# A change to a kernel

A Trainium2 kernel in raw Bass. Each change is traced through the code before it is run; then its result is given, and at the end why.

## The inputs

From the reference program:

~~~python
kernel_name = 'mk_seq_preln_d4_jaxref_r8_3e2077'
~~~

The reference program's inputs, by name, type and shape:

~~~text
L0_attn_x: float32 [16, 256, 128]
L0_attn_WQ: float32 [128, 128]
L0_attn_WK: float32 [128, 128]
L0_attn_WV: float32 [128, 128]
L0_attn_WO: float32 [128, 128]
L0_ffn_Wr: float32 [128, 8]
L0_ffn_br: float32 [8]
L0_ffn_W1: float32 [8, 128, 512]
L0_ffn_b1: float32 [8, 512]
L0_ffn_W2: float32 [8, 512, 128]
L0_ffn_b2: float32 [8, 128]
L1_attn_Wq: float32 [128, 128]
L1_attn_Wk: float32 [128, 128]
L1_attn_Wv: float32 [128, 128]
L1_attn_Wo: float32 [128, 128]
L1_ffn_g1: float32 [128]
L1_ffn_g2: float32 [128]
L1_ffn_Wq: float32 [128, 128]
L1_ffn_Wkc: float32 [32, 128]
L1_ffn_Wvc: float32 [32, 128]
L1_ffn_Wo: float32 [128, 128]
L1_ffn_Wr: float32 [8, 128]
L1_ffn_expert_bias: float32 [8]
L1_ffn_sW1: float32 [128, 128]
L1_ffn_sW2: float32 [128, 128]
L1_ffn_sW3: float32 [128, 128]
L1_ffn_eW1: float32 [8, 128, 128]
L1_ffn_eW2: float32 [8, 128, 128]
L1_ffn_eW3: float32 [8, 128, 128]
L2_attn_wqkv: float32 [128, 384]
L2_attn_wo: float32 [128, 128]
L2_ffn_n1_w: float32 [128]
L2_ffn_qkv_w: float32 [384, 128]
L2_ffn_o_w: float32 [128, 128]
L2_ffn_n2_w: float32 [128]
L2_ffn_gate_w: float32 [8, 128]
L2_ffn_up_w: float32 [512, 128]
L2_ffn_down_w: float32 [128, 512]
L3_attn_w_qkv: float32 [384, 128]
L3_attn_b_qkv: float32 [384]
L3_attn_w_out: float32 [128, 128]
L3_attn_b_out: float32 [128]
L3_ffn_qweights: int32 [6, 128, 128]
L3_ffn_scales: float32 [6, 128, 8]
L3_ffn_biases: float32 [6, 128]
L3_ffn_lora_a: float32 [6, 32, 128]
L3_ffn_lora_b: float32 [6, 128, 32]
L3_ffn_ln_gamma: float32 [3, 128]
L3_ffn_ln_beta: float32 [3, 128]
~~~

## The kernel

This version passes the check below. Parts that the changes do not touch are left out, as marked.

~~~python
from contextlib import ExitStack
import numpy as np
import concourse.bass as bass
from concourse import mybir
ALU = mybir.AluOpType
ACT = mybir.ActivationFunctionType
F32 = mybir.dt.float32
F32R = mybir.dt.float32r
BF16 = mybir.dt.bfloat16
U32 = mybir.dt.uint32
I32 = mybir.dt.int32
AX = mybir.AxisListType
P = 128
BATCH, SEQ = 16, 256
PAIR = 2
TOK = PAIR * SEQ
TILES = TOK // P
PASSES = BATCH // PAIR
HEADS, HD = 16, 8
GROUPS, QUAD = 4, 32
HPG = HEADS // GROUPS
V1 = HD + 1
V2 = 2 * V1
EXPERTS = 8
# ... lines 25 to 27 left out
MQH, MQD = 4, 32
MV1 = MQD + 1
BANKS = 4
# ... lines 31 to 38 left out
STAGES = {
# ... lines 40 to 53 left out
    "causal2": [("g", 1)] + HEADED,
    "mlp": [("g", 1), ("router", EXPERTS), ("up", FF0), ("down", FF0)],
    "arccos": [("q", P), ("k", P), ("v", P), ("o", P), ("bq", 1), ("bk", 1), ("bv", P), ("bo", 1)],
# ... lines 57 to 62 stand in the diff
        first, names = at, {}
        for name, width in parts:
            names[name] = (at, width)
# ... lines 66 to 68 left out
class Turn:
    def __init__(self, register, shift):
        self.register, self.shift = register, shift
    def count(self, per_pass, more):
        fixed = self.shift * per_pass + more
        return fixed if self.register is None else self.register * per_pass + fixed
class Signal:
    def __init__(self, sem, counts, ahead=0):
        self.sem, self.base, self.total, self.ahead = sem, {}, 0, ahead
        for stage in sorted(counts, key=ORDER.index):
            self.base[stage] = self.total
            self.total += counts[stage]
    def at(self, turn, stage, n=1):
        return turn.count(self.total, self.ahead + self.base[stage] + n)
    def before(self, turn):
        return turn.count(self.total, self.ahead)
ORDER = ["load", "causal0", "moe0", "causal1", "mqa", "moe1", "linear", "causal2", "mlp",
         "arccos", "qlora", "block0_in", "block0", "block1_in", "block1", "block2_in", "block2"]
CAUSAL = ("causal0", "causal1", "causal2")
# ... lines 88 to 106 stand in the diff
RESID = ["load", "causal0", "moe0", "causal1", "mqa", "moe1", "linear", "causal2", "mlp", "arccos",
         "block0_in", "block0", "block1_in", "block1", "block2_in", "block2"]
MROUNDS = PAIR * 3
MSETS = MROUNDS * 2
ESETS = PAIR * HPG
TRIOS = (3, 3, 2)
CSETS = GROUPS * len(TRIOS)
HEADW = SEQ + P
QSETS = PAIR * 2
UNITS = PAIR * 2
# ... lines 117 to 146 stand in the diff
    for half in halves:
        for _ in half:
            pass
# ... lines 150 to 183 stand in the diff
        self.wbc = self.qk
        self.v18 = sb("v18", [P, TILES, HEADS, V2])
        self.v9 = self.v18[:, :, :, 0:V1]
        if self.front:
            self.rden = sb("rden", [P, PAIR, 2 * MQH])
# ... lines 189 to 206 stand in the diff
        self.part_hi = scratch[:, 6 * TOK:7 * TOK]
        self.parts = {s: [parts[:, j * TOK:(j + 1) * TOK] for j in range(HPG)] for s in HEADED_STAGES}
        self.parts["arccos"] = [] if self.front else [self.y[:], self.z[:], self.sq[:], self.cen[:]]
# ... lines 210 to 216 left out
        self.gate = scratch[:, 5 * TOK:7 * TOK].rearrange("p (s t) -> p s t", s=2)
        self.lg, self.pr, self.t8, self.wtok = (sb(n, [P, TILES, EXPERTS]) for n in ("lg", "pr", "t8", "wtok"))
# ... lines 219 to 225 stand in the diff
        self.resid = signal("resid", {r: 1 for r in RESID}, ahead=1)
        self.norm_mean = signal("norm_mean", {n: 1 for n in centred})
# ... lines 228 to 238 left out
        self.q_ready = signal("q_ready", {s: 2 for s in HEADED_STAGES + ("arccos",)} | {"mqa": 1})
        self.k_ready = signal("k_ready", {s: 2 for s in HEADED_STAGES + ("arccos",)} | {"mqa": 1})
        self.v_ready = signal("v_ready", {s: 1 for s in ATTENTION})
        self.max_ps = signal("max_ps", {s: MSETS for s in CAUSAL} | {"mqa": 2 * TILES})
        self.max_done = signal("max_done", {s: MSETS for s in CAUSAL} | {"mqa": 2 * TILES})
        self.max_pair = signal("max_pair", {s: 1 for s in CAUSAL + ("mqa",)})
        self.negm_high = signal("negm_high", {s: 1 for s in CAUSAL + ("mqa",)})
        self.negm_ps = signal("negm_ps", {s: 1 for s in CAUSAL + ("mqa",)})
        self.negm_ready = signal("negm_ready", {s: 1 for s in CAUSAL + ("mqa",)})
        self.score_ps = signal("score_ps", {s: CSETS for s in CAUSAL} | {"linear": 2 * ESETS, "mqa": QSETS, "arccos": 2 * UNITS})
# ... lines 249 to 295 left out
        return self.z if stage in ("mqa", "causal2") else self.x
def build(nc, x_dram, w_dram, qw_dram, out_dram):
    cols, width = columns()
    with ExitStack() as ctx:
        def sb(name, shape, dt=F32):
            return ctx.enter_context(nc.sbuf_tensor(name, shape, dt))
        def sem(name):
# ... lines 303 to 336 stand in the diff
            src, _, centred, _, _, gain = NORMS[n]
            yield
            if centred:
                yield
                pe.wait_ge(*source(h, turn, n))
                nc.tensor.matmul(h.ps[:, centre_bank(n), :], C("centre"), h.buf[src][:], start=True, stop=True)\
                    .then_inc(h.norm_mean.sem, 1)
# ... lines 344 to 350 stand in the diff
            src, _, centred, eps, _, _ = NORMS[n]
            yield
# ... lines 353 to 356 left out
            else:
                yield
                act.wait_ge(*source(h, turn, n))
                nc.scalar.activation(h.sq[:], h.buf[src][:], ACT.Square).then_inc(h.norm_sq.sem, 1)
# ... lines 361 to 364 left out
            if n in TWICE:
                nc.scalar.activation(h.cen[:], h.ps[:, 1, :], ACT.Ln, scale=RMS_SCALE, bias=C("eps56")).then_inc(h.norm_ln.sem, 1)
                nc.scalar.activation(h.sq[:], h.ps[:, 1, :], ACT.Ln, bias=C(eps)).then_inc(h.norm_ln.sem, 1)
# ... lines 368 to 370 left out
            else:
                nc.scalar.activation(h.sq[:], h.ps[:, 1, :], ACT.Ln, bias=C(eps)).then_inc(h.norm_ln.sem, 1)
# ... lines 373 to 375 left out
        def norm_dve(dve, h, turn, n):
            src, dst, centred, _, _, gain = NORMS[n]
            yield
# ... lines 379 to 389 stand in the diff
                centred_x = h.ps[:, centre_bank(n), :]
                nc.vector.scalar_tensor_tensor(out=h.buf[dst][:], in0=centred_x, scalar=W(gain, "g"), in1=h.cen[:],
# ... lines 392 to 395 left out
            elif centred:
                nc.vector.tensor_tensor(h.buf[dst][:], h.ps[:, centre_bank(n), :], h.sq[:], ALU.mult).then_inc(h.norm_out.sem, 1)
# ... lines 398 to 403 stand in the diff
            for t in range(TILES):
                last = nc.tensor.matmul(h.ps[:, bank, t * n:(t + 1) * n], h.xn[:, t * P:(t + 1) * P], w,
                                        start=True, stop=True)
# ... lines 407 to 413 stand in the diff
                    pe.wait_ge(h.norm_out.sem, h.norm_out.at(turn, s, 2))
                last = nc.tensor.matmul(h.ps[:, g, :], W(s, "q")[:, g * P:(g + 1) * P], h.xn[:], start=True, stop=True)
# ... lines 416 to 428 left out
        def high_act(act, ps, high, sign, done):
            nc.scalar.activation(high.bitcast(F32R), ps, ACT.Copy, scale=C(sign)).then_inc(done.sem, 1)
# ... lines 431 to 433 left out
        def headed_project_act(act, h, turn, s):
            for i, (ps_sig, sign, high) in enumerate(((h.q_ps, "q_sign", h.q_high), (h.k_ps, "k_sign", h.k_high))):
                yield
                for c in range(2):
                    two = slice(2 * c, 2 * c + 2)
                    yield
                    act.wait_ge(ps_sig.sem, ps_sig.at(turn, s, c + 1))
                    if s == "linear":
                        nc.scalar.activation(h.rect[:, two, :], h.ps[:, two, :], ACT.Relu).then_inc(h.rect_ready.sem, 1)
# ... lines 443 to 450 left out
            nc.scalar.activation(h.v18[:].rearrange("p t h (c d) -> p (t h) c d", c=2)[:, :, :, 0:HD],
                                 values.unsqueeze(2).broadcast_to([P, TILES * HEADS, 2, HD]), ACT.Copy).then_inc(h.v_ready.sem, 1)
# ... lines 453 to 458 left out
        def split_queries_dve(dve, h, turn, s, src):
            for c in range(2):
                two = slice(2 * c, 2 * c + 2)
# ... lines 462 to 464 left out
        def split_keys_dve(dve, h, turn, s, src):
            for c in range(2):
                two = slice(2 * c, 2 * c + 2)
# ... lines 468 to 470 left out
        def mset(m):
            b, part, js = m // 6, m // 2 % 3, slice(2 * (m % 2), 2 * (m % 2) + 2)
# ... lines 473 to 507 left out
        def max_dve(dve, h, turn, s):
            for m in range(MSETS):
                yield
                b, qt, keys, g0, ng, js = mset(m)
                yield
                dve.wait_ge(h.max_ps.sem, h.max_ps.at(turn, s, m + 1))
                into = max_columns(h, slice(2 * b + qt, 2 * b + qt + 1), 0)[:, 0, js, g0:g0 + ng]
                nc.vector.tensor_reduce(into, h.ps[:, js, :].rearrange("p j (g k) -> p j g k", k=keys),
                                        AX.X, ALU.max, negate=True).then_inc(h.max_done.sem, 1)
            yield from max_end_dve(dve, h, turn, s, MSETS)
# ... lines 518 to 526 left out
        def trio(e):
            g, i = e // len(TRIOS), e % len(TRIOS)
            first = sum(TRIOS[:i])
# ... lines 530 to 606 left out
        def linear_pv_pe(pe, h, turn, s, e):
# ... lines 608 to 616 left out
            for g in range(GROUPS):
                hd = HPG * g + j
                out = h.ps[rows(g, V2), 3, b * SEQ:(b + 1) * SEQ]
                first, second = h.v18[:, 2 * b, hd, :], h.v18[:, 2 * b + 1, hd, :]
# ... lines 621 to 676 left out
        def heads_out_pe(pe, h, turn, s):
            yield
            pe.wait_ge(h.part_ready.sem, h.part_ready.at(turn, s, UNITS if s == "arccos" else HPG))
            for bank, pick, done in ((1, "den", h.den_ps), (0, "dense", h.yT_ps)):
                for j in range(HPG):
                    if s == "arccos":
                        part, chosen = h.parts[s][j], C(pick)[:, j * P:(j + 1) * P]
                    else:
                        part, chosen = h.split_parts[:, j * TOK:(j + 1) * TOK], picks[pick][:, j * P:(j + 1) * P]
                    last = nc.tensor.matmul(h.ps[:, bank, :], chosen, part, start=(j == 0), stop=(j == HPG - 1))
                last.then_inc(done.sem, 1)
            yield
            pe.wait_ge(h.yT_ready.sem, h.yT_ready.at(turn, s))
            nc.tensor.matmul(h.ps[:, 1, :], W(s, "o"), h.xn[:], start=True, stop=True).then_inc(h.o_ps.sem, 1)
        def heads_out_act(act, h, turn, s):
# ... lines 692 to 696 left out
            if s == "linear":
                nc.scalar.activation(recip, h.ps[:, 1, :], ACT.Ln, bias=C("lin_eps")).then_inc(h.den_ln.sem, 1)
# ... lines 699 to 703 left out
        def heads_out_dve(dve, h, turn, s):
# ... lines 705 to 707 left out
            nc.vector.tensor_tensor(h.xn[:], h.ps[:, 0, :], h.recip[s], ALU.mult).then_inc(h.yT_ready.sem, 1)
            yield from residual_dve(dve, h, turn, s)
        def residual_dve(dve, h, turn, s):
# ... lines 711 to 713 left out
            if s == "arccos":
                nc.vector.scalar_tensor_tensor(out=r[:], in0=h.ps[:, 1, :], scalar=W(s, "bo"), in1=r[:],
                                               op0=ALU.add, op1=ALU.add).then_inc(h.resid.sem, 1)
            else:
                nc.vector.tensor_tensor(r[:], r[:], h.ps[:, 1, :], ALU.add).then_inc(h.resid.sem, 1)
# ... lines 719 to 761 left out
        def mqa_out_pe(pe, h, turn, s):
# ... lines 763 to 769 left out
            nc.tensor.matmul(h.ps[:, 1, :], W(s, "o"), h.xn[:], start=True, stop=True).then_inc(h.o_ps.sem, 1)
        def mqa_out_act(act, h, turn, s):
            yield
            act.wait_ge(h.yT_ps.sem, h.yT_ps.at(turn, s))
# ... lines 774 to 780 stand in the diff
            values_pe(h, 2, W(s, "v"), MQD)
            for m in range(TILES):
# ... lines 783 to 857 left out
        def mqa_dve(dve, h, turn, s):
# ... lines 859 to 871 left out
                yield
                yield from mqa_norm_dve(dve, h, turn, s, b)
# ... lines 874 to 880 stand in the diff
            values_pe(h, 2, W(s, "v"), P)
            yield
            for i, (bank, square) in enumerate(((3, h.sq), (0, h.cen))):
                yield
                pe.wait_ge(h.arc_sq.sem, h.arc_sq.at(turn, s, i + 1))
                nc.tensor.matmul(h.ps[:, bank, :], C("blk8"), square[:], start=True, stop=True).then_inc(h.arc_norm_ps.sem, 1)
# ... lines 887 to 938 left out
        def arccos_act(act, h, turn, s):
# ... lines 940 to 956 left out
            for i, (sign, high) in enumerate((("q_sign", h.q_high), ("k_sign", h.k_high))):
                yield
                for c in range(2):
                    two = slice(2 * c, 2 * c + 2)
# ... lines 961 to 965 left out
            for u in range(UNITS):
                cosines = h.cosines[:, u % 2, :]
# ... lines 968 to 980 left out
        def arccos_sums_dve(dve, h, turn, s, u):
            yield
            dve.wait_ge(h.arc_pass.sem, h.arc_pass.at(turn, s, ARC_STEPS * (u + 1)))
            for kt in range(2):
                nc.vector.tensor_reduce(
                    h.nsum[:, kt, :].rearrange("p (g2 j) -> p j g2", g2=2),
                    h.cosines[:, u % 2, kt * 4 * TOK:(kt + 1) * 4 * TOK].rearrange("p (j g2 q) -> p j g2 q", g2=2, q=SEQ),
                    AX.X, ALU.add).then_inc(h.nsum_step.sem, 1)
# ... lines 989 to 999 left out
        def arccos_dve(dve, h, turn, s):
            yield
            dve.wait_ge(h.v_ps.sem, h.v_ps.at(turn, s))
            nc.vector.tensor_tensor(h.v9[:, :, :, 0:HD].rearrange("p t h d -> p (t h) d"),
                                    h.ps[:, 2, :].rearrange("p (h d) -> p h d", d=HD),
                                    W(s, "bv").unsqueeze(1).broadcast_to([P, TILES, P])
                                    .rearrange("p t (h d) -> p t h d", d=HD), ALU.add).then_inc(h.v_ready.sem, 1)
# ... lines 1007 to 1039 left out
                if 0 < u <= UNITS:
                    yield
            yield from heads_out_dve(dve, h, turn, s)
# ... lines 1043 to 1049 stand in the diff
            last.then_inc(h.logits_ps.sem, 1)
            if s == "moe0":
                yield
# ... lines 1053 to 1075 left out
        def router_act(act, h, turn, s):
# ... lines 1077 to 1091 left out
            else:
                yield
                act.wait_ge(h.wbc_ps.sem, h.wbc_ps.at(turn, s))
                nc.scalar.activation(h.wbc[:, 0:BANKS, :], h.ps[:], ACT.Copy).then_inc(h.wbc_ready.sem, 1)
        def router_dve(dve, h, turn, s):
            n = 0
            def step(ins, then_max=False):
# ... lines 1099 to 1102 left out
                if then_max:
                    dve.sem_inc(wait_carrier)
# ... lines 1105 to 1126 left out
            first, second = t8[:, :, 0:1], t8[:, :, 1:2]
# ... lines 1128 to 1166 left out
        def moe0_pe(pe, h, turn, s):
            yield from router_pe(pe, h, turn, s)
            w1, w2 = W(s, "w1"), W(s, "w2")
            for f in range(FSETS + 1):
# ... lines 1171 to 1181 left out
                if f > 0:
                    e, part = (f - 1) // 2, (f - 1) % 2
# ... lines 1184 to 1204 left out
        def moe0_dve(dve, h, turn, s):
            yield from router_dve(dve, h, turn, s)
            for e in range(EXPERTS):
# ... lines 1208 to 1214 left out
                nc.vector.scalar_tensor_tensor(out=h.tmp, in0=h.ps[:, 2 + e % 2, :], scalar=W(s, "b2")[:, e:e + 1],
                                               in1=h.wbc[:, e, :], op0=ALU.add, op1=ALU.mult).then_inc(h.ffn_taken.sem, 1)
# ... lines 1217 to 1219 left out
                nc.vector.tensor_tensor(h.x[:], h.x[:], h.tmp, ALU.add).then_inc(done.sem, 1)
# ... lines 1221 to 1249 left out
        def moe1_dve(dve, h, turn, s):
            yield from router_dve(dve, h, turn, s)
            for e in range(EXPERTS + 2):
# ... lines 1253 to 1262 left out
                if e > 0:
# ... lines 1264 to 1273 left out
                    yield
                    dve.wait_ge(h.ffn_taken.sem, h.ffn_taken.at(turn, s, f + 1))
# ... lines 1276 to 1283 stand in the diff
                yield
                if f > 0:
# ... lines 1286 to 1308 left out
        def mlp_dve(dve, h, turn, s):
# ... lines 1310 to 1316 left out
            nc.vector.tensor_tensor(h.z[:], h.z[:], h.tmp, ALU.add).then_inc(h.ffn_added.sem, 1)
            yield
            dve.wait_ge(h.ffn_added.sem, h.ffn_added.at(turn, s))
            nc.vector.tensor_tensor(h.x[:], h.x[:], h.z[:], ALU.add).then_inc(h.resid.sem, 1)
        def block_pe(pe, h, turn, s):
            i = int(s[-1])
            yield
            if i == 0:
                yield
                pe.wait_ge(h.norm_out.sem, h.norm_out.at(turn, "qlora"))
            else:
                pe.wait_ge(h.resid.sem, h.resid.at(turn, f"block{i - 1}"))
# ... lines 1329 to 1335 left out
        def block_act(act, h, turn, s):
# ... lines 1337 to 1342 left out
            nc.scalar.activation(h.sq[:], h.xn[:], ACT.Gelu, scale=W("qlora", "gamma")[:, i:i + 1],
                                 bias=W("qlora", "beta")[:, i:i + 1]).then_inc(h.gelu_ready.sem, 1)
        def block_dve(dve, h, turn, s):
# ... lines 1346 to 1349 left out
            nc.vector.tensor_scalar(h.y[:], h.ps[:, 2, :], bias[:, 2 * i:2 * i + 1], None, ALU.add).then_inc(h.resid.sem, 1)
# ... lines 1351 to 1354 left out
            nc.vector.scalar_tensor_tensor(out=out[:], in0=h.ps[:, 3, :], scalar=bias[:, 2 * i + 1:2 * i + 2],
                                           in1=h.z[:], op0=ALU.add, op1=ALU.add).then_inc(done.sem, 1)
            if i == 2:
                yield
                dve.wait_ge(h.lin_sum.sem, h.lin_sum.at(turn, s))
                nc.vector.tensor_tensor(h.z[:], h.x[:], h.y[:], ALU.add).then_inc(h.resid.sem, 1)
# ... lines 1361 to 1364 left out
            in_table[0] = name
        def run(eng, runs, stage_of, before_back=None):
# ... lines 1367 to 1431 stand in the diff
            pe.wait_ge(consts_ready, CONSTS)
            run(pe, PE_RUNS, {"norm": norm_pe, "causal": headed_pe, "linear": headed_pe, "mqa": mqa_pe, "moe0": moe0_pe,
                     "moe1": moe1_pe, "mlp": mlp_pe, "arccos": arccos_pe, "block": block_pe}, lora_pe)
        @block.scalar
        def _(act):
            act.wait_ge(loaded["const"], 16)
            act.wait_ge(consts_ready, CONSTS)
            run(act, ACT_RUNS, {"norm": norm_act, "causal": headed_act, "linear": headed_act, "mqa": mqa_act, "moe0": moe0_act,
# ... lines 1440 to 1446 stand in the diff
            dve.wait_ge(loaded["lora"], 16)
# ... lines 1448 to 1454 stand in the diff
            dve.wait_ge(loaded["const"], 16)
            dve.wait_ge(loaded["masks"], 16)
            nc.vector.tensor_copy(ident_bf[:], C("ident")).then_inc(consts_ready, 1)
            nc.vector.tensor_copy(mask_q[:], W("masks", "mask_q")).then_inc(consts_ready, 1)
            nc.vector.tensor_copy(before_bf[:], W("masks", "before")).then_inc(consts_ready, 1)
            nc.vector.tensor_copy(max_rows[:], C("max_rows")).then_inc(consts_ready, 1)
# ... lines 1461 to 1468 stand in the diff
    p = np.arange(P)
    head, dim = p // HD, p % HD
# ... lines 1471 to 1473 left out
    den = np.zeros((P, HPG, P), np.float32)
    for first in (0, V1):
        den[QUAD * (head // HPG) + first + HD, head % HPG, p] = 1.0
    dense = np.zeros((P, HPG, P), np.float32)
    for first in (0, V1):
# ... lines 1479 to 1487 left out
    return {"ident": np.eye(P, dtype=np.float32), "blk8": (head[:, None] == head[None, :]).astype(np.float32),
# ... lines 1489 to 1494 left out
            "iota": np.tile(np.arange(EXPERTS, dtype=np.float32), (P, 1)), "eps5": col(1e-5), "eps6": col(1e-6), "eps56": col(1e-11),
            "half": col(0.5), "one": col(1.0), "ln1024": col(np.log(1024.0)), "lin_eps": col(LIN_EPS), "den": den.reshape(P, -1), "dense": dense.reshape(P, -1)}
def _quadrants(w, rows_first):
    heads = w.reshape(P, HPG, GROUPS, HD).transpose(0, 2, 1, 3) if rows_first else w.reshape(P, GROUPS, HPG, HD)
    return np.tile(heads[:, :, :, None, :], (1, 1, 1, QUAD // HD, 1)).reshape(P, GROUPS * P)
# ... lines 1500 to 1506 left out
def kernel(**inputs):
# ... lines 1508 to 1516 left out
    both = {n: np.concatenate([a[f"L1_ffn_e{n}"], a[f"L1_ffn_s{n}"][None]], 0) for n in ("W1", "W2", "W3")}
    parts = {
# ... lines 1519 to 1524 left out
        "mqa": {"g": a["L1_ffn_g1"][:, None], "q": a["L1_ffn_Wq"].T, "k": np.tile(a["L1_ffn_Wkc"].T, (1, MQH)),
# ... lines 1526 to 1545 left out
    args.append(nc.dram_tensor("out_dram", (P, BATCH * SEQ), F32, kind="ExternalOutput").ap())
# ... lines 1547 to 1550 left out
~~~

## The check

Each version is built for the chip and then run in the instruction-level simulator with its race detector on. The run must end, and the outputs must be finite and agree with the reference within bounds. A version can fail by a data race, a semaphore race, a deadlock, NaN or inf, wrong values, a read of memory that it has not written, or a refusal by the build. The simulator fills memory that was never written with NaN and refuses most reads of bytes that still belong to an earlier tile.

## Change 1, to the kernel above

~~~diff
--- before.py
+++ after.py
@@ -57,6 +57,8 @@
     "qlora": [("bias", 6), ("gamma", 3), ("beta", 3)],
 }
 ONCE = ("masks", "lora")
+LOADS = {"const": ("const",), "masks": ("masks",), "first": ("causal0",), "moe0": ("moe0",), "front": ("causal1", "mqa", "moe1"),
+         "lora": ("lora",), "back": ("qlora", "linear"), "late": ("causal2", "mlp", "arccos")}
 def columns():
     out, at = {}, 0
     for stage, parts in STAGES.items():
@@ -88,19 +90,19 @@
 HEADED_STAGES = ("causal0", "causal1", "linear", "causal2")
 ATTENTION = HEADED_STAGES + ("mqa", "arccos")
 NORMS = {
-    "causal0": ("x", "xn", True, "eps5", ("resid", "load"), None),
-    "moe0": ("x", "xn", True, "eps5", ("resid", "causal0"), None),
-    "causal1": ("x", "xn", True, "eps5", ("resid", "moe0"), None),
-    "mqa": ("x", "xn", True, "eps5", ("resid", "causal1"), "mqa"),
-    "moe1": ("z", "xn", False, "eps6", ("resid", "mqa"), "moe1"),
-    "linear": ("x", "xn", True, "eps5", ("handed", "moe1"), None),
-    "causal2": ("x", "xn", True, "eps5", ("resid", "linear"), "causal2"),
-    "mlp": ("z", "xn", False, "eps6", ("resid", "causal2"), "mlp"),
-    "arccos": ("x", "xn", True, "eps5", ("resid", "mlp"), None),
-    "qlora": ("x", "z", True, "eps5", ("resid", "arccos"), None),
-    "block0": ("y", "xn", True, "eps5", ("resid", "block0_in"), None),
-    "block1": ("y", "xn", True, "eps5", ("resid", "block1_in"), None),
-    "block2": ("y", "xn", True, "eps5", ("resid", "block2_in"), None),
+    "causal0": ("x", "xn", True, "eps5", "load", None),
+    "moe0": ("x", "xn", True, "eps5", "causal0", None),
+    "causal1": ("x", "xn", True, "eps5", "moe0", None),
+    "mqa": ("x", "xn", True, "eps5", "causal1", "mqa"),
+    "moe1": ("z", "xn", False, "eps6", "mqa", "moe1"),
+    "linear": ("x", "xn", True, "eps5", "load", None),
+    "causal2": ("x", "xn", True, "eps5", "linear", "causal2"),
+    "mlp": ("z", "xn", False, "eps6", "causal2", "mlp"),
+    "arccos": ("x", "xn", True, "eps5", "mlp", None),
+    "qlora": ("x", "z", True, "eps5", "arccos", None),
+    "block0": ("y", "xn", True, "eps5", "block0_in", None),
+    "block1": ("y", "xn", True, "eps5", "block1_in", None),
+    "block2": ("y", "xn", True, "eps5", "block2_in", None),
 }
 TWICE = ("mqa", "causal2")
 RMS_SCALE = 1.0 + 1e-6
@@ -117,30 +119,19 @@
 UHEADS = HEADS // 2
 ARC_STEPS = 6
 FSETS = EXPERTS * 2
-PE_RUNS = (
-    1, 2, 1, 1, 1, 2, 2, 2, 2, 1, 2, 2, 2, 10, 1, 8, 1, 8, 1, 3, 3, 1, 2, 2, 2, 3, 2, 2, 1, 1, 1, 1, 1, 2, 2, 2,
-    1, 1, 1, 1, 1, 1, 1, 1, 1, 1, 1, 2, 2, 2, 1, 3, 2, 1, 2, 2, 1, 2, 1, 2, 1, 2, 1, 2, 2, 2, 1, 2, 1, 2, 2, 2,
-    1, 1, 1, 4, 1, 2, 2, 3, 1, 1, 2, 2, 2, 3, 1, 4, 1, 1, 1, 1, 2, 3, 1, 1, 2, 1, 1, 1, 2, 2, 1, 2, 2, 2, 1, 14,
-    3, 1, 2, 1, 2, 2, 1, 1, 1, 2, 2, 2, 1, 1, 1, 1, 4, 1, 2, 2, 2, 1, 1, 1, 5, 3, 2, 1, 1, 1, 4, 1, 70,
-)
-ACT_RUNS = (
-    1, 3, 2, 3, 3, 5, 3, 4, 2, 1, 1, 22, 2, 3, 2, 1, 2, 2, 14, 2, 2, 2, 2, 2, 1, 2, 2, 5, 2, 5, 2, 2, 3, 5, 2,
-    2, 3, 2, 1, 7, 2, 4, 7, 5, 4, 3, 4, 2, 4, 3, 4, 7, 5, 3, 3, 3, 4, 3, 12, 28, 15, 3, 2, 2, 3, 3, 4, 2, 1, 3,
-    1, 9, 2, 2, 2, 3, 2, 1, 72,
-)
-DVE_RUNS = (
-    1, 1, 1, 2, 2, 3, 3, 2, 3, 1, 4, 4, 2, 3, 2, 4, 4, 1, 4, 1, 4, 3, 4, 3, 2, 12, 2, 18, 2, 2, 2, 4, 4, 2, 3,
-    1, 2, 1, 1, 3, 2, 3, 2, 4, 2, 4, 2, 7, 2, 3, 1, 1, 1, 1, 1, 2, 1, 26, 2, 2, 3, 2, 2, 1, 1, 2, 5, 1, 4, 1, 4,
-    2, 10, 1, 5, 1, 1, 2, 2, 3, 74,
-)
+REGION = 67392
+PE_RUNS = {"fronts": (), "both": (), "backs": ()}
+ACT_RUNS = {"fronts": (), "both": (), "backs": ()}
+DVE_RUNS = {"fronts": (), "both": (), "backs": ()}
 FRONT = [("norm", "causal0"), ("causal", "causal0"), ("norm", "moe0"), ("moe0", "moe0"), ("norm", "causal1"),
          ("causal", "causal1"), ("norm", "mqa"), ("mqa", "mqa"), ("norm", "moe1"), ("moe1", "moe1")]
 BACK = [("norm", "linear"), ("linear", "linear"), ("norm", "causal2"), ("causal", "causal2"),
         ("norm", "mlp"), ("mlp", "mlp"), ("norm", "arccos"), ("arccos", "arccos"), ("norm", "qlora"),
         ("block", "block0"), ("block", "block1"), ("block", "block2")]
 def weave(runs, halves):
-    for half in halves:
-        next(half)
+    if runs:
+        for half in halves:
+            next(half)
     for i, steps in enumerate(runs):
         for _ in range(steps):
             next(halves[i % 2], None)
@@ -150,34 +141,48 @@
 def in_turn(parts, turn, stage_of):
     for kind, name in parts:
         yield from stage_of[kind](turn, name)
+class Region:
+    def __init__(self, nc, ctx, name, size):
+        self.nc, self.ctx, self.name, self.size = nc, ctx, name, size
+        ctx.enter_context(nc.sbuf_tensor(f"{name}_region", [P, size // 4], F32))
+        self.base = nc.sbuf_base - size
+        self.ps = ctx.enter_context(nc.psum_tensor(f"{name}_ps", [P, BANKS, 512], F32))
+        self.sems, self.spent = {}, {}
+    def sem(self, sig):
+        if sig not in self.sems:
+            self.sems[sig] = self.ctx.enter_context(self.nc.semaphore(f"{self.name}_{sig}"))
+        return self.sems[sig]
 class Half:
-    def __init__(self, nc, ctx, name, parts):
-        stages = {n for _, n in parts} | {f"block{i}_in" for i in range(3)} | {"load"}
-        self.front = parts is FRONT
+    def __init__(self, region, name, parts, passes):
+        nc = region.nc
+        stages = {n for _, n in parts} | {"load"}
+        self.front, self.region, self.passes = parts is FRONT, region, passes
         if not self.front:
-            stages -= {"load"}
-        else:
-            stages -= {f"block{i}_in" for i in range(3)}
+            stages |= {f"block{i}_in" for i in range(3)}
         norms = [n for kind, n in parts if kind == "norm"] + [n for kind, n in parts if kind == "block"]
-        def sb(buf, shape, dt=F32):
-            return ctx.enter_context(nc.sbuf_tensor(f"{name}_{buf}", shape, dt))
+        def sb(buf, shape, dt=F32, size=4):
+            out = nc.alloc_sbuf_tensor_at(f"{name}_{buf}", shape, dt, offset=region.base + used[0])
+            used[1] = used[0]
+            used[0] += -(-size * int(np.prod(shape[1:])) // 32) * 32
+            assert used[0] <= region.size
+            return out
         def rounded(buf, shape, first=0):
-            return nc.alloc_sbuf_tensor_at(f"{name}_{buf}", shape, F32R, offset=last_at[0] + 4 * first)
-        def at_last(buf, shape):
-            out = sb(buf, shape)
-            last_at[0] = nc.sbuf_base - 4 * int(np.prod(shape[1:]))
-            return out
-        last_at = [0]
+            return nc.alloc_sbuf_tensor_at(f"{name}_{buf}", shape, F32R, offset=region.base + used[1] + 4 * first)
+        used = [0, 0]
         def signal(sig, counts, ahead=0):
             mine = {s: n for s, n in counts.items() if s in stages}
-            return Signal(ctx.enter_context(nc.semaphore(f"{name}_{sig}")), mine, ahead) if mine else None
-        self.ps = ctx.enter_context(nc.psum_tensor(f"{name}_ps", [P, BANKS, 512], F32))
+            if not mine:
+                return None
+            out = Signal(region.sem(sig), mine, region.spent.get(sig, ahead))
+            region.spent[sig] = out.ahead + passes * out.total
+            return out
+        self.ps = region.ps
         self.x = sb("x", [P, TOK])
         self.z = sb("z", [P, TOK])
         self.xn = sb("xn", [P, TOK])
         self.cen = sb("cen", [P, TOK])
         self.sq = sb("sq", [P, TOK])
-        self.qk = at_last("qk", [P, 2 * GROUPS, TOK])
+        self.qk = sb("qk", [P, 2 * GROUPS, TOK])
         qkr = rounded("qkr", [P, 2 * GROUPS, TOK])
         self.q4, self.k4 = self.qk[:, 0:GROUPS, :], self.qk[:, GROUPS:, :]
         self.q4r, self.k4r = qkr[:, 0:GROUPS, :], qkr[:, GROUPS:, :]
@@ -189,18 +194,17 @@
             self.v33 = sb("v33", [P, TILES, MV1])
             self.xin = sb("xin", [P, TOK])
             scratch = sb("scratch", [P, 7 * TOK])
-            parts = at_last("parts", [P, HPG * TOK])
+            parts = sb("parts", [P, HPG * TOK])
             self.split_parts = rounded("split_parts", [P, HPG * TOK])
             self.negm, self.maxTr = sb("negm", [P, TILES, P]), sb("maxTr", [P, TOK], F32R)
             self.ytok = scratch[:, 6 * TOK:7 * TOK].rearrange("p (t c) -> p t c", t=TILES)
         else:
             self.vs = sb("vs", [P, 2, UHEADS, V1])
             self.nsum = sb("nsum", [P, 2, UHEADS])
-            scratch = at_last("cosines", [P, 2 * 2 * UHEADS * SEQ])
+            scratch = sb("cosines", [P, 2 * 2 * UHEADS * SEQ])
             self.cosines = scratch[:, :].rearrange("p (u c) -> p u c", u=2)
             self.maxTr = rounded("maxTr", [P, TOK], 13 * TOK)
             self.split_parts = rounded("split_parts", [P, HPG * TOK], 8 * TOK)
-            self.scratch = scratch
             parts = scratch[:, 8 * TOK:12 * TOK]
             self.negm = scratch[:, 12 * TOK:13 * TOK].rearrange("p (t c) -> p t c", t=TILES)
             self.y = sb("y", [P, TOK])
@@ -219,7 +223,7 @@
         if self.front:
             self.ixf, self.oh1, self.oh2, self.ohs = (sb(n, [P, TILES, EXPERTS]) for n in ("ixf", "oh1", "oh2", "ohs"))
             self.ix = sb("ix", [P, TILES, EXPERTS], U32)
-            self.ohs_bf = sb("ohs_bf", [P, TILES, EXPERTS], BF16)
+            self.ohs_bf = sb("ohs_bf", [P, TILES, EXPERTS], BF16, 2)
         self.s1, self.s2, self.s3, self.s4 = (sb(n, [P, TILES, 1]) for n in ("s1", "s2", "s3", "s4"))
         self.buf = {"x": self.x, "z": self.z, "xn": self.xn, "y": None if self.front else self.y}
         centred = [n for n in norms if NORMS[n][2]]
@@ -303,34 +307,47 @@
             return ctx.enter_context(nc.semaphore(name))
         skip = cols["const"][0]
         wts = sb("wts", [P, width - skip])
+        wts_base = nc.sbuf_base - 4 * (width - skip)
+        picks = {}
+        for n in ("den", "dense"):
+            first = cols["const"][2][n][0] - skip
+            picks[n] = nc.alloc_sbuf_tensor_at(f"picks_{n}", [P, HPG * P], F32R, offset=wts_base + 4 * first)
         weff = sb("weff", [P, 6 * P])
+        weff_int = nc.alloc_sbuf_tensor_at("weff_int", [P, 6 * P], I32, offset=nc.sbuf_base - 4 * 6 * P)
         ident_bf, mask_q, before_bf, ones_bf = (
             sb(n, [P, P], BF16) for n in ("ident_bf", "mask_q", "before_bf", "ones_bf"))
         zero_bf = sb("zero_bf", [P, 1], BF16)
         max_rows = sb("max_rows", [P, GROUPS], F32R)
-        picks = {n: sb(f"picks_{n}", [P, HPG * P], F32R) for n in ("den", "dense")}
-        front, back = Half(nc, ctx, "front", FRONT), Half(nc, ctx, "back", BACK)
-        once = back.scratch[:, 0:skip]
-        qint = back.scratch[:, skip:skip + 6 * P].bitcast(I32)
+        handed = [sb(f"handed{i}", [P, TOK]) for i in range(2)]
+        one, two = Region(nc, ctx, "one", REGION), Region(nc, ctx, "two", REGION)
+        one_front, two_front = Half(one, "front", FRONT, PASSES - 1), Half(two, "front2", FRONT, 1)
+        two_back, one_back = Half(two, "back", BACK, PASSES - 1), Half(one, "back2", BACK, 1)
+        def once_at(s):
+            first = cols["arccos" if s == "masks" else "causal2"][0] - skip
+            return wts[:, first:first + cols[s][1] - cols[s][0]]
         def W(stage, name):
             at, n = cols[stage][2][name]
-            return once[:, at:at + n] if stage in ONCE else wts[:, at - skip:at - skip + n]
+            if stage in ONCE:
+                return once_at(stage)[:, at - cols[stage][0]:at - cols[stage][0] + n]
+            return wts[:, at - skip:at - skip + n]
         def C(name):
             return W("const", name)
-        loaded = {s: sem(f"loaded_{s}") for s in STAGES}
+        loaded = {g: sem(f"loaded_{g}") for g in LOADS}
+        group = {s: g for g, stages in LOADS.items() for s in stages}
         qint_loaded = sem("qint_loaded")
         consts_ready = sem("consts_ready")
         wait_carrier = sem("wait_carrier")
         dequant_step = sem("dequant_step")
         lora_ps = sem("lora_ps")
         weff_ready = sem("weff_ready")
-        xin_loaded = sem("xin_loaded")
+        xin_loaded = {one_front: sem("xin_loaded"), two_front: sem("xin2_loaded")}
+        moved = sem("moved")
         out_stored = sem("out_stored")
+        def weights_of(s):
+            return loaded[group[s]], 16 * len(LOADS[group[s]])
         block = ctx.enter_context(nc.Block())
         def source(h, turn, n):
-            kind, after = NORMS[n][4]
-            sig = {"resid": h.resid, "handed": front.resid}[kind]
-            return sig.sem, sig.at(turn, after)
+            return h.resid.sem, h.resid.at(turn, NORMS[n][4])
         def centre_bank(n):
             return 3 if n in TWICE else 0
         def norm_pe(pe, h, turn, n):
@@ -344,7 +361,7 @@
             yield
             if gain:
                 yield
-                pe.wait_ge(loaded[gain], 16)
+                pe.wait_ge(*weights_of(gain))
             pe.wait_ge(h.norm_sq.sem, h.norm_sq.at(turn, n))
             nc.tensor.matmul(h.ps[:, 1, :], C("mean"), h.sq[:], start=True, stop=True).then_inc(h.norm_var.sem, 1)
         def norm_act(act, h, turn, n):
@@ -379,11 +396,13 @@
             if n == "causal0":
                 yield
                 dve.wait_ge(h.resid.sem, h.resid.before(turn))
-                dve.wait_ge(xin_loaded, turn.count(16, 16))
+                dve.wait_ge(xin_loaded[h], turn.count(16, 16))
                 nc.vector.tensor_copy(h.x[:], h.xin[:]).then_inc(h.resid.sem, 1)
-            if n == "causal2":
+            if n == "causal2" and h is two_back:
                 yield
                 dve.wait_ge(out_stored, turn.count(16, 16))
+            if n == "linear":
+                yield from take_over_dve(dve, h, turn)
             yield
             dve.wait_ge(h.norm_rstd.sem, h.norm_rstd.at(turn, n))
             if n in TWICE:
@@ -398,6 +417,21 @@
             else:
                 nc.vector.scalar_tensor_tensor(out=h.buf[dst][:], in0=h.buf[src][:], scalar=W(gain, "g"), in1=h.sq[:],
                                                op0=ALU.mult, op1=ALU.mult).then_inc(h.norm_out.sem, 1)
+        def take_over_dve(dve, h, turn):
+            yield
+            dve.wait_ge(h.resid.sem, h.resid.before(turn))
+            dve.wait_ge(two_front.resid.sem, two_front.resid.at(Turn(None, 0), "moe1"))
+            if h is one_back:
+                dve.wait_ge(one_front.resid.sem, one_front.resid.at(Turn(None, PASSES - 2), "moe1"))
+                nc.vector.tensor_copy(h.x[:], handed[1][:]).then_inc(h.resid.sem, 1)
+                return
+            dve.wait_ge(one_front.resid.sem, one_front.resid.at(turn, "moe1"))
+            dve.wait_ge(moved, turn.count(1, 1))
+            nc.vector.tensor_copy(h.x[:], handed[0][:]).then_inc(h.resid.sem, 1)
+            if turn.register is not None:
+                yield
+                dve.wait_ge(h.resid.sem, h.resid.at(turn, "load"))
+                nc.vector.tensor_copy(handed[0][:], handed[1][:]).then_inc(moved, 1)
         def rows(j, n):
             return slice(QUAD * j, QUAD * j + n)
         def values_pe(h, bank, w, n):
@@ -407,7 +441,7 @@
             last.then_inc(h.v_ps.sem, 1)
         def headed_project_pe(pe, h, turn, s):
             yield
-            pe.wait_ge(loaded[s], 16)
+            pe.wait_ge(*weights_of(s))
             pe.wait_ge(h.norm_out.sem, h.norm_out.at(turn, s))
             for g in range(GROUPS):
                 if g == centre_bank(s) and s in TWICE:
@@ -774,7 +808,7 @@
             nc.scalar.activation(h.xn[:], h.ps[:, 0, :], ACT.Copy).then_inc(h.yT_ready.sem, 1)
         def mqa_pe(pe, h, turn, s):
             yield
-            pe.wait_ge(loaded[s], 16)
+            pe.wait_ge(*weights_of(s))
             pe.wait_ge(h.norm_out.sem, h.norm_out.at(turn, s))
             nc.tensor.matmul(h.ps[:, 0, :], W(s, "q"), h.xn[:], start=True, stop=True).then_inc(h.q_ps.sem, 1)
             nc.tensor.matmul(h.ps[:, 1, :], W(s, "k"), h.xn[:], start=True, stop=True).then_inc(h.k_ps.sem, 1)
@@ -874,7 +908,7 @@
             yield from residual_dve(dve, h, turn, s)
         def arccos_pe(pe, h, turn, s):
             yield
-            pe.wait_ge(loaded[s], 16)
+            pe.wait_ge(*weights_of(s))
             pe.wait_ge(h.norm_out.sem, h.norm_out.at(turn, s))
             nc.tensor.matmul(h.ps[:, 0, :], W(s, "q"), h.xn[:], start=True, stop=True).then_inc(h.q_ps.sem, 1)
             nc.tensor.matmul(h.ps[:, 1, :], W(s, "k"), h.xn[:], start=True, stop=True).then_inc(h.k_ps.sem, 1)
@@ -1043,7 +1077,7 @@
         def router_pe(pe, h, turn, s):
             yield
             pe.wait_ge(h.norm_out.sem, h.norm_out.at(turn, s))
-            pe.wait_ge(loaded[s], 16)
+            pe.wait_ge(*weights_of(s))
             for t in range(TILES):
                 last = nc.tensor.matmul(h.ps[:, 0, t * EXPERTS:(t + 1) * EXPERTS], h.xn[:, t * P:(t + 1) * P],
                                         W(s, "router"), start=True, stop=True)
@@ -1276,8 +1310,10 @@
                     nc.vector.tensor_tensor(h.z[:], h.z[:], h.tmp, ALU.add).then_inc(h.ffn_added.sem, 1)
             yield
             dve.wait_ge(h.ffn_added.sem, h.ffn_added.at(turn, s, EXPERTS + 1))
-            dve.wait_ge(back.resid.sem, back.resid.before(turn))
-            nc.vector.tensor_tensor(back.x[:], h.x[:], h.z[:], ALU.add).then_inc(h.resid.sem, 1)
+            into = handed[0] if h is one_front and turn.register is None else handed[1]
+            if turn.register is not None:
+                dve.wait_ge(moved, turn.count(1, 1))
+            nc.vector.tensor_tensor(into[:], h.x[:], h.z[:], ALU.add).then_inc(h.resid.sem, 1)
         def mlp_pe(pe, h, turn, s):
             yield from router_pe(pe, h, turn, s)
             for f in range(3):
@@ -1367,65 +1403,70 @@
             def half(h, parts, turn):
                 return in_turn(parts, turn, {kind: lambda t, s, f=f: f(eng, h, t, s) for kind, f in stage_of.items()})
             table(None)
-            weave((), [half(front, FRONT, Turn(None, 0))])
+            weave(runs["fronts"], [half(one_front, FRONT, Turn(None, 0)), half(two_front, FRONT, Turn(None, 0))])
             table(None)
             if before_back:
                 before_back(eng)
-            with eng.Fori(0, PASSES - 1) as i:
-                weave(runs, [half(front, FRONT, Turn(i, 1)), half(back, BACK, Turn(i, 0))])
+            with eng.Fori(0, PASSES - 2) as i:
+                weave(runs["both"], [half(one_front, FRONT, Turn(i, 1)), half(two_back, BACK, Turn(i, 0))])
             table(None)
-            weave((), [half(back, BACK, Turn(None, PASSES - 1))])
+            weave(runs["backs"], [half(two_back, BACK, Turn(None, PASSES - 2)), half(one_back, BACK, Turn(None, 0))])
         @block.sync
         def _(sp):
             def load(s):
                 first, end, _ = cols[s]
-                into = once[:, first:end] if s in ONCE else wts[:, first - skip:end - skip]
-                sp.dma_start(into, w_dram[:, first:end]).then_inc(loaded[s], 16)
+                into = once_at(s) if s in ONCE else wts[:, first - skip:end - skip]
+                sp.dma_start(into, w_dram[:, first:end]).then_inc(loaded[group[s]], 16)
             def load_x(p, tokens):
                 if not isinstance(p, Turn):
                     p = Turn(None, p)
-                sp.wait_ge(front.resid.sem, front.resid.at(p, "load"))
+                sp.wait_ge(one_front.resid.sem, one_front.resid.at(p, "load"))
                 sp.sem_inc(wait_carrier)
-                sp.dma_start(front.xin[:], x_dram[:, tokens]).then_inc(xin_loaded, 16)
-            def store(p, tokens):
-                sp.wait_ge(back.resid.sem, back.resid.at(p, "block2"))
+                sp.dma_start(one_front.xin[:], x_dram[:, tokens]).then_inc(xin_loaded[one_front], 16)
+            def store(h, p, tokens):
+                sp.wait_ge(h.resid.sem, h.resid.at(p, "block2"))
                 sp.sem_inc(wait_carrier)
-                sp.dma_start(out_dram[:, tokens], back.z[:]).then_inc(out_stored, 16)
+                sp.dma_start(out_dram[:, tokens], h.z[:]).then_inc(out_stored, 16)
             load("const")
             load("masks")
-            sp.dma_start(front.xin[:], x_dram[:, 0:TOK]).then_inc(xin_loaded, 16)
+            sp.dma_start(one_front.xin[:], x_dram[:, 0:TOK]).then_inc(xin_loaded[one_front], 16)
+            sp.dma_start(two_front.xin[:], x_dram[:, TOK:2 * TOK]).then_inc(xin_loaded[two_front], 16)
             for s in ("causal0", "moe0", "causal1", "mqa", "moe1"):
                 load(s)
-            load_x(0, slice(TOK, 2 * TOK))
+            load_x(0, slice(2 * TOK, 3 * TOK))
             load("lora")
-            sp.dma_start(qint, qw_dram).then_inc(qint_loaded, 16)
-            for s in ("qlora", "linear", "causal2", "mlp", "arccos"):
+            sp.dma_start(weff_int[:], qw_dram).then_inc(qint_loaded, 16)
+            for s in ("qlora", "linear"):
                 load(s)
-            with sp.Fori(0, PASSES - 2) as i:
-                load_x(Turn(i, 1), bass.ds(i * TOK + 2 * TOK, TOK))
-                store(Turn(i, 0), bass.ds(i * TOK, TOK))
-            for p in range(PASSES - 2, PASSES):
-                store(Turn(None, p), slice(p * TOK, (p + 1) * TOK))
+            sp.wait_ge(weff_ready, 1)
+            sp.sem_inc(wait_carrier)
+            for s in ("causal2", "mlp", "arccos"):
+                load(s)
+            with sp.Fori(0, PASSES - 3) as i:
+                load_x(Turn(i, 1), bass.ds(i * TOK + 3 * TOK, TOK))
+                store(two_back, Turn(i, 0), bass.ds(i * TOK, TOK))
+            for p in range(PASSES - 3, PASSES - 1):
+                store(two_back, Turn(None, p), slice(p * TOK, (p + 1) * TOK))
+            store(one_back, Turn(None, 0), slice((PASSES - 1) * TOK, PASSES * TOK))
             sp.wait_ge(out_stored, (PASSES + 1) * 16)
         @block.gpsimd
         def _(pool):
-            nc.gpsimd.memset(front.v18[:], 1.0).then_inc(consts_ready, 1)
-            nc.gpsimd.memset(back.v18[:], 1.0).then_inc(consts_ready, 1)
+            for h in (one_front, two_front):
+                nc.gpsimd.memset(h.v18[:], 1.0).then_inc(consts_ready, 1)
+                nc.gpsimd.memset(h.negm[:], 0.0).then_inc(consts_ready, 1)
+                nc.gpsimd.memset(h.v33[:], 1.0).then_inc(consts_ready, 1)
             nc.gpsimd.memset(zero_bf[:], 0.0).then_inc(consts_ready, 1)
-            nc.gpsimd.memset(front.negm[:], 0.0).then_inc(consts_ready, 1)
-            nc.gpsimd.memset(back.negm, 0.0).then_inc(consts_ready, 1)
-            nc.gpsimd.memset(front.v33[:], 1.0).then_inc(consts_ready, 1)
-            nc.gpsimd.memset(back.z[:], 0.0).then_inc(out_stored, 16)
-        CONSTS = 13
+            nc.gpsimd.memset(handed[0][:], 0.0).then_inc(out_stored, 16)
+        CONSTS = 14
         def lora_pe(pe):
             pe.wait_ge(loaded["lora"], 16)
             for i in range(6):
-                last = nc.tensor.matmul(back.ps[:, i // 4, i % 4 * P:(i % 4 + 1) * P],
+                last = nc.tensor.matmul(two_back.ps[:, i // 4, i % 4 * P:(i % 4 + 1) * P],
                                         W("lora", "la")[0:RANK, i * P:(i + 1) * P],
                                         W("lora", "lb")[0:RANK, i * P:(i + 1) * P], start=True, stop=True)
             last.then_inc(lora_ps, 1)
             pe.wait_ge(weff_ready, 1)
-            pe.wait_ge(loaded["qlora"], 16)
+            pe.wait_ge(*weights_of("qlora"))
         @block.tensor
         def _(pe):
             pe.wait_ge(loaded["const"], 16)
@@ -1440,7 +1481,7 @@
                       "moe1": moe1_act, "mlp": mlp_act, "arccos": arccos_act, "block": block_act})
         def dequant_dve(dve):
             dve.wait_ge(qint_loaded, 16)
-            nc.vector.tensor_copy(weff[:], qint).then_inc(dequant_step, 1)
+            nc.vector.tensor_copy(weff[:], weff_int[:]).then_inc(dequant_step, 1)
             dve.wait_ge(dequant_step, 1)
             nc.vector.tensor_scalar(weff[:], weff[:], 1.0 / 7.5, -1.0, ALU.mult, ALU.add).then_inc(dequant_step, 1)
             dve.wait_ge(dequant_step, 2)
@@ -1448,7 +1489,7 @@
             nc.vector.tensor_tensor(weff[:], weff[:], W("lora", "scale"), ALU.mult).then_inc(dequant_step, 1)
             dve.wait_ge(dequant_step, 3)
             dve.wait_ge(lora_ps, 1)
-            nc.vector.tensor_tensor(weff[:], weff[:], back.ps[:, 0:2, :].rearrange("p a b -> p (a b)")[:, 0:6 * P], ALU.add)\
+            nc.vector.tensor_tensor(weff[:], weff[:], two_back.ps[:, 0:2, :].rearrange("p a b -> p (a b)")[:, 0:6 * P], ALU.add)\
                 .then_inc(weff_ready, 1)
         @block.vector
         def _(dve):
@@ -1461,8 +1502,9 @@
             nc.vector.tensor_copy(ones_bf[:], W("masks", "ones")).then_inc(consts_ready, 1)
             for name in picks:
                 nc.vector.tensor_copy(picks[name][:], C(name)).then_inc(consts_ready, 1)
-            nc.vector.memset(front.x[:], 0.0).then_inc(front.resid.sem, 1)
-            nc.vector.memset(back.x[:], 0.0).then_inc(back.resid.sem, 1)
+            for h in (one_front, two_front):
+                nc.vector.memset(h.x[:], 0.0).then_inc(h.resid.sem, 1)
+            nc.vector.memset(handed[1][:], 0.0).then_inc(moved, 1)
             run(dve, DVE_RUNS, {"norm": norm_dve, "causal": headed_dve, "linear": headed_dve, "mqa": mqa_dve, "moe0": moe0_dve,
                       "moe1": moe1_dve, "mlp": mlp_dve, "arccos": arccos_dve, "block": block_dve}, dequant_dve)
 def _constants():
~~~

### Trace

1. The hunks in order.
- `LOADS`: eight load semaphores replace one per stage; waits become `weights_of`.
- `NORMS`: every source is now a `resid` stage, and `linear` reads "load".
- `PE_RUNS`, `ACT_RUNS`, `DVE_RUNS` become dicts of empty tuples; `weave` primes only `if runs`.
- `Region`: one SBUF block of 67392 bytes, four PSUM banks and one set of semaphores, shared by a front `Half` and a later back `Half`; `spent` carries the counts over.
- `Half`: buffers placed by offset; back loses its own memsets of `v18` and `negm`.
- `build`: `picks` alias `wts`, `weff_int` aliases `weff`, `once_at` puts masks and lora in later weights; `handed[0..1]`, `moved`, `xin_loaded` per front.
- `take_over_dve` is new; `moe1_dve` writes `handed`.
- `run`, SP loads and stores, Pool memsets, `CONSTS`, lora and dequant are retargeted.

2. Which image pair goes where? `PASSES` = 16/2 = 8. `one_front` runs 7 passes (tokens 0, then 2 to 7), `two_front` one (tokens 1). `two_back` stores pairs 0 to 6 and `one_back` pair 7. Loads: `load_x(0, slice(2 * TOK, 3 * TOK))`, then i = 0..4 loads pairs 3 to 7. Final wait: (8+1)*16 = 144 = 16 from the memset plus 8 stores. The mapping adds up.

3. Does the shared `resid` count line up? Front has load, causal0, moe0, causal1, mqa, moe1 = 6 with ahead 1. In region two, `spent` = 1 + 1*6 = 7, so `two_back.resid.before` at pass 0 is 7, met by the last `moe1` increment; the copy into `h.x` makes 8 = `at(turn, "load")`. In region one, 1 + 7*6 = 43, and `one_back` starts at 43. The counts close.

4. `CONSTS = 14`: Pool gives 3 per front = 6 plus `zero_bf` = 7; DVE gives `ident_bf`, `mask_q`, `before_bf`, `max_rows`, `ones_bf` = 5 and two `picks` = 14. It matches.

5. Does back read ones in `v18` that nobody set? Both halves place x, z, xn, cen, sq (5*512), qk (4096), then `v18` at float 6656. Same bytes as the front's `v18` in that region, memset to 1.0, and the printed value writes cover only the first HD of each V1. Closed by equal offsets.

6. Is back `negm` finite without its memset? Back: 6656 + 1152 + vs 144 + nsum 16 = 7968, plus 12*512 = 14112. Front: 7808 + 16 + 136 (v33 padded to 544 bytes) + 512 + 3584 + 2048 = 14104 for `negm`, with `maxTr` from 14616. Back `negm` covers 14112..14624: memset front `negm` plus eight floats of `maxTr`. The lines writing `maxTr` are left out, so those eight floats stay undetermined; no failure follows from them.

7. Are the aliased weights safe? Masks are copied on DVE before the x memsets; lora loads only after `load_x(0, ...)` has waited on a later DVE increment. The overwriting loads of causal2, mlp and arccos wait for `weff_ready`, which follows the lora reads by PE (`lora_ps`) and DVE (`dequant_step`, 3). Closed. Grouped semaphores are waited on at the whole total (48 for three loads), as the Trainium skill's DMA page requires for landed data.

8. Is the Pool memset of `handed[0]` ordered with the first write there? `nc.gpsimd.memset(handed[0][:], 0.0).then_inc(out_stored, 16)` signals only `out_stored`. In the prologue, `into = handed[0]` is written by DVE for `one_front` with `turn.register is None`, so no `moved` wait. The only printed DVE wait on `out_stored` is in `causal2` of `two_back`, later. `consts_ready` increments all precede this memset on Pool and do not cover it. Nothing printed orders the two writes. In time they lie far apart: the memset runs at the start and the DVE write comes after a full front pass. This is a possible B.

9. In what order does DVE get the loop body? `weave(runs["both"], [half(one_front, FRONT, Turn(i, 1)), half(two_back, BACK, Turn(i, 0))])` with `DVE_RUNS["both"]` = `()`. Priming is skipped, the `enumerate(runs)` loop makes no trip, and what remains is `for half in halves:` / `for _ in half:` / `pass`. So all of `one_front`'s DVE instructions are emitted first, then all of `two_back`'s. The `yield`s interleave nothing.

10. Can that order satisfy `moved`? Its increments are the setup `nc.vector.memset(handed[1][:], 0.0).then_inc(moved, 1)` (value 1) and `nc.vector.tensor_copy(handed[0][:], handed[1][:]).then_inc(moved, 1)` in `take_over_dve`, once per loop pass of `two_back`.
At the end of `moe1_dve`, with a register turn, DVE does `dve.wait_ge(moved, turn.count(1, 1))`. For `Turn(i, 1)` this is i*1 + 1*1 + 1 = i + 2.
First trip, i = 0: needed 2, present 1. The second increment sits in `two_back`'s pass 0, behind this wait on the same DVE stream. The Trainium skill gives each engine its own instruction stream with one program counter, and the VectorE queue is strict FIFO, so DVE cannot reach it.

11. Can anything else raise `moved`? No printed Pool, SP, PE or ACT line touches it. Could the prologue supply it? `weave(runs["fronts"], ...)` runs fronts only; `take_over_dve` is reached only by `n == "linear"`, a back norm. So `moved` is 1 on entry. A middle trip i = 3 would need 5 with 4 present, and the last, i = 5, needs 7 with 6 present: the same gap each time.

12. What of PE and ACT, also sequential? They emit `one_front` pass 1, whose work does not need `two_back`, then block in `two_back`'s first norm: PE waits for `resid` "load" from DVE, which never comes, and ACT for PE's `norm_mean`. SP waits for "block2" in `store`. Every engine stops.

13. Ranking. The DVE wait `moved >= 2` in the first loop trip is unsatisfiable on every schedule. The unordered memset of `handed[0]` comes earlier in program order, but is a hazard only in the formal sense, its accesses being far apart; it is the runner-up. The forecast is a hang: an in-order DVE waits for its own later copy, since the empty run lists leave the halves unwoven.

Verdict before the run: it deadlocks (chance of passing: 4 in 100).

### Result

The version failed with a data race.

~~~text
RaceCondition: Single-core race (core 0)
WRITE(handed0) without proper synchronization with prior op WRITE(handed0) which is Pool instruction #12, but this WRITE is only synchronized with Pool instructions through #11.
Prior Instruction I-228 :  PL Memset out=[dt.float32@handed0_set:[[512, 128], [1, 512]]] mode=Const constant=0  update:S[out_stored]+=16
Current Instruction I-9281 : DVE TensorTensor wait:S[one_ffn_added]>=16 out=[dt.float32@handed0_set:[[512, 128], [1, 512]]] in=[dt.float32@front_x_52_set:[[512, 128], [1, 512]], dt.float32@front_z_53_set:[[512, 128], [1, 512]]] op=AluOpType.add  update:S[one_resid]++1
~~~

## Trying a fix

Step 8 found this: Pool instruction #12, the `handed[0]` memset, signals only `out_stored`, while DVE I-9281 knows Pool through #11. A wait there supplies the order. Step 10's `moved` wait and, as far as the printed lines show, `lora_pe` after `two_front` in their shared banks lack ordering too.

~~~diff
--- before.py
+++ after.py
@@ -1312,4 +1312,6 @@
             dve.wait_ge(h.ffn_added.sem, h.ffn_added.at(turn, s, EXPERTS + 1))
             into = handed[0] if h is one_front and turn.register is None else handed[1]
+            if into is handed[0]:
+                dve.wait_ge(out_stored, 16)
             if turn.register is not None:
                 dve.wait_ge(moved, turn.count(1, 1))
@@ -1409,5 +1411,5 @@
                 before_back(eng)
             with eng.Fori(0, PASSES - 2) as i:
-                weave(runs["both"], [half(one_front, FRONT, Turn(i, 1)), half(two_back, BACK, Turn(i, 0))])
+                weave(runs["both"], [half(two_back, BACK, Turn(i, 0)), half(one_front, FRONT, Turn(i, 1))])
             table(None)
             weave(runs["backs"], [half(two_back, BACK, Turn(None, PASSES - 2)), half(one_back, BACK, Turn(None, 0))])
@@ -1461,4 +1463,5 @@
         def lora_pe(pe):
             pe.wait_ge(loaded["lora"], 16)
+            pe.wait_ge(two_front.resid.sem, two_front.resid.at(Turn(None, 0), "moe1"))
             for i in range(6):
                 last = nc.tensor.matmul(two_back.ps[:, i // 4, i % 4 * P:(i % 4 + 1) * P],
~~~

The memset's 16 now precedes the first `handed[0]` write. With `two_back` first, trip i raises `moved` to i + 2 before `one_front` asks for it; `two_back` needs only earlier front passes and stores. `lora_pe` waits for count 7, which DVE reaches before dequantising. The remaining risk is a hidden race between the shared halves in left-out lines, or a wrong value; it is moderate. Chance of passing: 77 in 100.

The patched version read memory that it had not written, or went out of bounds.

~~~text
RuntimeError: Attempt to read data for sbuf tensor back_v18_119 (id: 88) accessed memory that's potentially conflicting with
  - front2_v18_89 (line 164, 
~~~

### A second try, on top of the first

The first patch held: the race on `handed0` is gone, and a fault it hid shows. The message, cut after "line 164,", says a read through `back_v18_119` meets bytes that belong to `front2_v18_89`. Step 5 found equal offsets and took them as enough, but the ones were written only through `two_front`'s tensor; dropping the memset of `back.v18` set this off. A repair must write `v18` through each back tensor after that region's last front pass. The dropped `back.negm` memset may leave the same gap, in its unwritten columns. So DVE sets both there, counted on `dequant_step`, 5 then 7. `C(pick)` in `heads_out_pe` likewise reads `wts` after `picks` overwrote it; it should read `picks`.

~~~diff
--- before.py
+++ after.py
@@ -418,4 +418,8 @@
                 nc.vector.scalar_tensor_tensor(out=h.buf[dst][:], in0=h.buf[src][:], scalar=W(gain, "g"), in1=h.sq[:],
                                                op0=ALU.mult, op1=ALU.mult).then_inc(h.norm_out.sem, 1)
+        def own_back_dve(dve, h, steps):
+            nc.vector.memset(h.v18[:], 1.0).then_inc(dequant_step, 1)
+            nc.vector.memset(h.negm, 0.0).then_inc(dequant_step, 1)
+            dve.wait_ge(dequant_step, steps)
         def take_over_dve(dve, h, turn):
             yield
@@ -424,4 +428,5 @@
             if h is one_back:
                 dve.wait_ge(one_front.resid.sem, one_front.resid.at(Turn(None, PASSES - 2), "moe1"))
+                own_back_dve(dve, h, 7)
                 nc.vector.tensor_copy(h.x[:], handed[1][:]).then_inc(h.resid.sem, 1)
                 return
@@ -715,5 +720,5 @@
                 for j in range(HPG):
                     if s == "arccos":
-                        part, chosen = h.parts[s][j], C(pick)[:, j * P:(j + 1) * P]
+                        part, chosen = h.parts[s][j], picks[pick][:, j * P:(j + 1) * P].bitcast(F32)
                     else:
                         part, chosen = h.split_parts[:, j * TOK:(j + 1) * TOK], picks[pick][:, j * P:(j + 1) * P]
@@ -1495,4 +1500,5 @@
             nc.vector.tensor_tensor(weff[:], weff[:], two_back.ps[:, 0:2, :].rearrange("p a b -> p (a b)")[:, 0:6 * P], ALU.add)\
                 .then_inc(weff_ready, 1)
+            own_back_dve(dve, two_back, 5)
         @block.vector
         def _(dve):
~~~

Each back `v18` and `negm` is now written through its own tensor after the front of its region ends, and before DVE raises the `norm_out` that releases projection. `dequant_step` stands at 3 before the first pair and 5 before the second, so 5 and 7 are exact. The bitcast keeps the arccos operand F32. Another read of overlaid bytes in left-out lines may still stop the run; that risk is substantial. Chance of passing: 66 in 100.

The patched version passed the check.

The run confirms that the race and the refused `v18` read are gone; it was not run on a chip. The wait on `out_stored` orders the two writes of `handed[0]`. The second patch restores the back memsets that the change dropped. For `v18`, on the printed lines, that memset writes the 1.0 that step 5 already found at those bytes, so it changes no value that is used and only meets the check's rule. No run tests the `lora_pe`, `negm`, `C(pick)` or loop-order hunk alone; the first two guess at left-out lines. "must write" is too strong: writing and reading through the front's tensor would do. "lack ordering too" is false of `moved`: its wait could be reached but never met, since the increment that it needed came behind it on DVE.

## Why change 1 failed

The deciding rule comes from the first message: an earlier write by another engine to the same bytes must be covered by a synchronization that includes it, however long ago it was issued. The kernel before the change memset `back.z`, and DVE waited on `out_stored` in `causal2` before rewriting `z`.

The second rule is the check's own: bytes last written through an earlier tensor may, for most reads, not be read through another, even at the same address. Before the change each half had its own `v18` and its own memset.

On a chip the order is equally absent, since the Trainium skill says engines synchronize only through semaphores. Harm would need that memset to land after a whole front pass, which is unlikely; a late one would zero the first handed image pair. Not run on a chip.

The trace in hindsight. Step 8 found the exact pair, then step 13 demoted it: "is a hazard only in the formal sense, its accesses being far apart". That assumed the detector judges by time. The stated check fails a version for accesses that nothing orders, and step 8 had already written "Nothing printed orders the two writes". The add is in the prologue, before the `Fori` in which the hang would arise, so the race is met first and on every schedule.

Step 5's "Closed by equal offsets" is the other slip: it settles which values lie there, while the check also asks through which tensor they were written. Step 6's "no failure follows from them" did not ask it either, for the bytes of back `negm` that only a front tensor wrote. Step 7 did not look at `C(pick)`, which reads `wts` after `picks` wrote the same bytes. No run shows either of these two refused.

Steps 9 to 12 hold on the printed code as a further fault. The race stopped the run before it, so the hang was never run. The patched version does not have it, because `two_back` comes first in the loop and its copy precedes the wait.

To carry over. When a dummy memset that carries a semaphore credit is moved to another buffer, check that every later access to that buffer by another engine is ordered after the memset, for example by a wait on that semaphore. A conflicting pair on two engines that nothing orders is a race to this detector however far apart its accesses run, so rank it by its place in the program. When two tensors are laid over the same bytes, check also that the bytes read through either one were last written through that same one.
